# A change to a kernel

A Trainium2 kernel in raw Bass. Each change is traced through the code before it is run; then its result is given, and at the end why.

## The inputs

From the reference program:

~~~python
kernel_name = 'mk_audio_tower_d1_tok_audfeat256_r4_fd8a9b'
~~~

The reference program's inputs, by name, type and shape:

~~~text
x: float32 [4, 750, 64]
L0_tok_W_qry: float32 [64, 64]
L0_tok_W_key: float32 [64, 64]
L0_tok_v: float32 [64]
L0_tok_b: float32 [64]
L0_attn_ln1_g: float32 [64]
L0_attn_ln1_b: float32 [64]
L0_attn_qkv_w: float32 [64, 192]
L0_attn_qkv_b: float32 [192]
L0_attn_bias_table: float32 [1023]
L0_attn_scale: float32 []
L0_attn_proj_w: float32 [64, 64]
L0_attn_proj_b: float32 [64]
L0_attn_ln2_g: float32 [64]
L0_attn_ln2_b: float32 [64]
L0_ffn_gate_w: float32 [64, 8]
L0_ffn_gate_b: float32 [8]
L0_ffn_W1: float32 [8, 64, 128]
L0_ffn_b1: float32 [8, 128]
L0_ffn_W2: float32 [8, 128, 64]
L0_ffn_b2: float32 [8, 64]
~~~

## The kernel

This version passes the check below. Parts that the changes do not touch are left out, as marked.

~~~python
from contextlib import ExitStack
import concourse.bass as bass
from concourse import mybir
ALU = mybir.AluOpType
ACT = mybir.ActivationFunctionType
AX = mybir.AxisListType
F32 = mybir.dt.float32
F32R = mybir.dt.float32r
B, L, C = 4, 750, 64
WIN = 9
NW = L - WIN + 1
P = 14 * WIN
NT = -(-NW // P)
NP = NT * P
HALF = NP // 2
TAIL = WIN - 1
GROUPS = NP // WIN + 1
TW = GROUPS * WIN
QKW = 776
H, E = 128, 8
EPS = 1e-5
BIG = 3.0e38
TABLE = 1023
EDGE = 96
NE = P - EDGE
LO = 32
RC = 3
TS = 3
MH = NW // 2
LEAD = 2 * NW - 2 - (TABLE - 1)
ZW = (NT - 1) * P + NW
GROUPS_T = P // WIN + 1
EXT = ZW + P
TALL = 72
VW = 32
PAIR = 2 * P
NX = (NT - 1) * WIN
GT = 3
NG = B * NT // GT
CWS = (NT - 1) * E + TALL
QE = E // 2
LAG, TURN = 6, 4
def at_least(eng, sem, value):
    if isinstance(value, int) and value <= 0:
        return
    eng.wait_ge(sem, value)
def by_slot(*batches):
    slots = {}
    for b, parts in enumerate(batches):
        for part, slot in enumerate(parts):
            slots.setdefault(slot, []).append((b, part))
    return slots
def audio_tower(nc, xrow, xcol, w_qry, w_key, tok_v, tok_b, ln1_g, ln1_b, qkv_w, qkv_b, rtable, scale,
                proj_w, proj_b, ln2_g, ln2_b, gate_w, gate_b, w1, b1, w2, b2, out):
    with ExitStack() as ctx:
        def sb(name, shape, dt=F32):
            return ctx.enter_context(nc.sbuf_tensor(name, shape, dt))
        def sem(name):
            return ctx.enter_context(nc.semaphore(name))
        ps = ctx.enter_context(nc.psum_tensor("ps", [128, 8, 512], F32))
        table_ext = nc.dram_tensor("table_ext", (EXT,), F32)
        gate_rows = nc.dram_tensor("gate_rows", (B * E * NP,), F32)
        def f32(t):
            return t.bitcast(F32)
# ... lines 65 to 74 left out
        qkc = sb("qkc", [128, 2])
        wqkv = sb("wqkv", [128, 3 * C])
        wqk = sb("wqk", [128, 2, 2, C])
        wqk_h, wqk_l = sb("wqk_h", [128, 2, 2 * C], F32R), sb("wqk_l", [128, 2, 2 * C], F32R)
        bvc, tvc = sb("bvc", [C, 1]), sb("tvc", [C, 1])
        wvt = sb("wvt", [C, C])
        wproj = sb("wproj", [C, C])
        fmean = sb("fmean", [128, 2])
        wvp = sb("wvp", [128, C])
# ... lines 84 to 139 left out
        RG = 8
# ... lines 141 to 147 left out
        wq_in, wk_in, tokb_in, tokv_in = sem("wq_in"), sem("wk_in"), sem("tokb_in"), sem("tokv_in")
        xrow_in, attw_in, foldw_in, ffnw_in = sem("xrow_in"), sem("attw_in"), sem("foldw_in"), sem("ffnw_in")
        ext_out, hankel_in, stored = sem("ext_out"), sem("hankel_in"), sem("stored")
        pad_set, blank_set, ident_set, const_set, edge_set, mask_step, fold_prep = (
            sem("pad_set"), sem("blank_set"), sem("ident_set"), sem("const_set"), sem("edge_set"),
            sem("mask_step"), sem("fold_prep"))
        prep_dve, prep_mm, prep_act = sem("prep_dve"), sem("prep_mm"), sem("prep_act")
        qk_mm, k_ev, q_ev = sem("qk_mm"), sem("k_ev"), sem("q_ev")
        sum_dve, f_mm = sem("sum_dve"), sem("f_mm")
# ... lines 157 to 170 left out
        q_mm, q_out, s_mm, s_max, p_done = (sem("q_mm"), sem("q_out"), sem("s_mm"),
                                               sem("s_max"), sem("p_done"))
# ... lines 173 to 185 left out
        TOKW, ATTW, FOLDW, FFNW = 2 * 16, 12 * 16, 2 * 16, 11 * 16
        REST = L - (NT - 1) * P
        KCH = 2 * (WIN // RC)
        KC = 2 * B * E
        block = ctx.enter_context(nc.Block())
        S0 = B * NT
        def x(*slots):
            return tuple(S0 + n for n in slots)
        PE_POST = by_slot((15.5, 16, 16.5, 19.5, 20.5), (21, 21.5, 22.5) + x(3, 5), x(7, 9, 11, 18, 20), x(22, 24, 27, 34, 36))
        ACT_POST = by_slot((16, 16, 18, 20, 21), (21, 22, 23) + x(4, 6), x(8, 10, 13, 19, 21), x(23, 25, 29, 35, 37))
        DVE_POST = by_slot((9,) * 3 + (11,) * 5 + (13,) + (17,) * 4 + (18,) * 6 + (19,) * 7,
# ... lines 197 to 199 left out
        POOL_POST = by_slot((9, 12), (15, 19), (22,) + x(2), x(5, 13))
        SECOND = {1: "rows", 2: "keys", 3: "queries"}
        HALVES = {n: n - 4 for n in range(4, 16)}
        VALUES = {4: 1, 10: 2, 13: 3}
        UP = (6, 4, 6, 4)
        OUT = (1, 5, 7, 7)
        def high_copies(u):
            return 4 * (u // 6) + min(u % 6 + 1, 4)
        def low_copies(u):
            return 4 * (u // 6) + (min(u % 6 + 1, 2) if u % 6 < 4 else u % 6 - 1)
        def tanhs_until(k, r):
            return RC * k + r + 1
        assert all(sum(p[0] == b for ps in DVE_POST.values() for p in ps) == 26 for b in range(B))
        def halves(bank, rows=128):
            return ps[0:rows, bank:bank + 2, 0:HALF]
        def cols(t):
            return t.rearrange("p (h n) -> p h n", h=2)
        @block.sync
        def _(sp):
            def col(t):
                return t.rearrange("(c a) -> c a", a=1)
            sp.wait_ge(pad_set, 1)
            sp.dma_start(xT[:, 0, 0:L], xcol[0]).then_inc(x_in[0], 16)
            sp.wait_ge(blank_set, 1)
            for hf in range(2):
                rows = slice(C * hf, C * hf + C)
                sp.dma_start(wk2[rows, rows], w_key).then_inc(wk_in, 16)
            sp.dma_start(xT[:, 1, 0:L], xcol[1]).then_inc(x_in[1], 16)
            for hf in range(2):
                rows = slice(C * hf, C * hf + C)
                sp.dma_start(gcol[rows, :], col(ln1_g)).then_inc(attw_in, 16)
                sp.dma_start(wqkv[rows, :], qkv_w).then_inc(attw_in, 16)
                sp.dma_start(bcol[rows, :], col(ln1_b)).then_inc(attw_in, 16)
                for n in range(2):
                    sp.dma_start(qkb[rows, n:n + 1], col(qkv_b[C * n:C * n + C])).then_inc(attw_in, 16)
            sp.wait_ge(pad_set, 2)
            for b in range(B):
                j, hf = b // 2, b % 2
                sp.dma_start(xr[0:P, j, 0:NT - 1, hf, :],
                             xrow[b, 0:(NT - 1) * P, :].rearrange("(i p) c -> p i c", p=P)).then_inc(xrow_in, 16)
                sp.dma_start(xr[0:REST, j, NT - 1, hf, :], xrow[b, (NT - 1) * P:L, :]).then_inc(xrow_in, 16)
            sp.dma_start(bass.AP(table_ext, 0, [[1, LEAD], [1, 1]]),
                         bass.AP(rtable.tensor, 0, [[0, LEAD], [1, 1]])).then_inc(ext_out, 16)
            sp.dma_start(table_ext.ap()[LEAD:LEAD + TABLE], rtable).then_inc(ext_out, 16)
            rest = EXT - LEAD - TABLE
            sp.dma_start(table_ext.ap()[LEAD + TABLE:EXT], rtable[0:rest]).then_inc(ext_out, 16)
            for b in range(B):
                for first, row, n in ((1, 0, 3), (2, 3, 2)):
                    sp.dma_start(x_next[WIN * row:WIN * (row + n), b, :],
                                 bass.AP(xrow.tensor, (b * L + first * P) * C, [[PAIR * C, n], [C, WIN], [1, C]])
                                 ).then_inc(xnext_in, 16)
            sp.dma_start(bvc[:, :], col(qkv_b[2 * C:3 * C])).then_inc(attw_in, 16)
            sp.dma_start(wproj[:, :], proj_w).then_inc(attw_in, 16)
            sp.dma_start(scalec[:, :], bass.AP(scale.tensor, 0, [[0, 128], [1, 1]])).then_inc(foldw_in, 16)
            sp.dma_start(projb[:, 0, :], bass.AP(proj_b.tensor, 0, [[0, P], [1, C]])).then_inc(foldw_in, 16)
            for dst, src, n in ((g2b, ln2_g, C), (b2b, ln2_b, C), (gateb, gate_b, E)):
                sp.dma_start(dst[:, 0, :], bass.AP(src.tensor, 0, [[0, P], [1, n]])).then_inc(ffnw_in, 16)
            sp.wait_ge(ext_out, 48)
            sp.dma_start(hankel[:, :], bass.AP(table_ext, 0, [[1, P], [1, ZW]])).then_inc(hankel_in, 16)
            for hf in range(2):
                rows = slice(C * hf, C * hf + C)
                sp.dma_start(gatew[rows, :], gate_w).then_inc(ffnw_in, 16)
                sp.dma_start(w1s[rows, :, :], w1.rearrange("e c h -> c e h")).then_inc(ffnw_in, 16)
            sp.dma_start(b1s[:, :], b1).then_inc(ffnw_in, 16)
            sp.dma_start(w2s[:, :, :], w2.rearrange("e h c -> h e c")).then_inc(ffnw_in, 16)
            for hf in range(2):
                sp.dma_start(b2c[C * hf:C * hf + C, :], b2.rearrange("(j h) c -> h c j", h=2)[hf],
                             allow_slow_non_contiguous=True).then_inc(ffnw_in, 16)
            def gates(b):
                for h in range(2):
                    sp.wait_ge(cw_h, 2 * b + h + 1)
                    sp.dma_start(bass.AP(gate_rows, b * E * NP + HALF * h, [[NP, E], [1, HALF]]),
                                 frow[LO * h:LO * h + E, :]).then_inc(gate_out[h], 16)
                if b == 1:
                    sp.wait_ge(s_mm, 2 * NT)
                if b >= 2:
                    sp.wait_ge(yg_done, E * (b - 1))
                for h in range(2):
                    sp.wait_ge(gate_out[h], 16 * (b + 1))
                    for hf in range(2):
                        sp.dma_start(gb[b % 2][C * hf:C * hf + C, :, HALF * h:HALF * h + HALF],
                                     bass.AP(gate_rows, (b * E + hf) * NP + HALF * h,
                                             [[0, C], [2 * NP, QE], [1, HALF]])).then_inc(gate_in[b % 2][h], 16)
            gates(0)
# ... lines 284 to 292 left out
        def add_window(eng, k, r):
            j, res = k // (WIN // RC), RC * (k % (WIN // RC)) + r
            q = qbuf[:, j, res:res + TW].rearrange("p (g i) -> p g i", i=WIN)
            key = kbuf[:, j, res:res + TW].rearrange("p (g i) -> p g i", i=WIN)[:, :, 0:1]
            return eng.tensor_tensor(ts[:, k % TS, r, :].rearrange("p (g i) -> p g i", i=WIN), q,
                                     key.to_broadcast([128, GROUPS, WIN]), ALU.add)
# ... lines 299 to 337 left out
            def first_power(g, w):
                pool.wait_ge(ln1_var, g + 1)
                return nc.gpsimd.tensor_tensor(w[:, 5, :], w[:, 4, :], half_neg[:, 0:w.shape[2]], ALU.pow)
            def normalize(b):
                w = ln[:, b // 2, :, NT * (b % 2):NT * (b % 2) + NT]
                pool.wait_ge(ln1_pow, (0, 3, 4, 4)[b])
                at_least(pool, n1_pool, b - 1)
                nc.gpsimd.tensor_tensor(off_mean[:, :, :], h0[:, b, :, :],
                                        w[:, 0, :].unsqueeze(2).to_broadcast([P, NT, C]), ALU.add).then_inc(n1_off, 1)
                pool.wait_ge(n1_off, b)
                if b >= 2:
                    pool.wait_ge(hT_mm, b - 1)
                nc.gpsimd.tensor_tensor(n1[:, b % 2, :, :, :], off_mean[:, :, :].unsqueeze(2).to_broadcast([P, NT, 2, C]),
                                        w[:, 5, :].unsqueeze(2).unsqueeze(3).to_broadcast([P, NT, 2, C]),
                                        ALU.mult).then_inc(n1_pool, 1)
# ... lines 353 to 371 left out
            def link(ins):
                links[0] += 1
                ins.then_inc(pool_chain, 1)
                pool.wait_ge(pool_chain, links[0])
            def post(b, part):
                def wide(t):
                    return t[:, :, :].to_broadcast([P, NT, C])
                def rows(t):
                    return t.unsqueeze(2).to_broadcast([P, NT, C])
# ... lines 381 to 391 left out
            def gather(p):
                n, q = p // QE, p % QE
                pool.wait_ge(yg_done, p + 1)
                if q > 1:
                    pool.wait_ge(yg_chain, (QE - 2) * n + q - 1)
                ins = nc.gpsimd.tensor_tensor(yg[n % 2][:, 0, :], yg[n % 2][:, 0, :], yg[n % 2][:, q, :], ALU.add)
                ins.then_inc(y_acc if q == QE - 1 else yg_chain, 1)
# ... lines 399 to 405 left out
        def _(dve):
# ... lines 407 to 418 left out
            def spread_v():
                dve.wait_ge(tokv_in, TOKW)
                nc.vector.tensor_copy(bass.AP(v9, 0, [[WIN * VW, 128], [VW + 1, WIN], [WIN, 2]]),
                                      v2[:, :].unsqueeze(1).to_broadcast([128, WIN, 2])).then_inc(prep_dve, 2)
            def queries():
                dve.wait_ge(qk_mm, 1)
                dve.wait_ge(tokb_in, TOKW)
                nc.vector.tensor_scalar(cols(qbuf[:, 0, 4:4 + NP]), halves(6), tokb[:, 0:1], None,
                                        ALU.add).then_inc(q_ev, 1)
            def weights():
                dve.wait_ge(attw_in, ATTW)
                w = wqkv[:, 0:2 * C].rearrange("p (n c) -> p n c", n=2).unsqueeze(2).to_broadcast([128, 2, 2, C])
                nc.vector.tensor_scalar(wqk[:, :, :, :], w, gcol[:, 0:1], None, ALU.mult).then_inc(prep_dve, 1)
                centred(wproj[:, :], fmean[0:C, 0:1], 1)
            def weights_split():
                flat_w = wqk[:, :, :, :].rearrange("p n d c -> p n (d c)")
                dve.wait_ge(prep_dve, 3)
                nc.vector.tensor_copy(wqk_h[:, :, :], flat_w).then_inc(prep_dve, 1)
                dve.wait_ge(prep_dve, 8)
                nc.vector.tensor_tensor(wqk_l[:, :, :], flat_w, f32(wqk_h[:, :, :]),
                                        ALU.subtract).then_inc(prep_dve, 1)
            def centred(t, mean, steps):
                nc.vector.tensor_reduce(mean, t, AX.X, ALU.add).then_inc(fold_prep, 1)
                dve.wait_ge(fold_prep, steps)
                nc.vector.scalar_tensor_tensor(out=t, in0=mean.to_broadcast([t.shape[0], C]), scalar=-1.0 / C, in1=t,
                                               op0=ALU.mult, op1=ALU.add).then_inc(fold_prep, 1)
            def weights_out():
                dve.wait_ge(prep_mm, 3)
                dve.wait_ge(prep_act, 1)
                nc.vector.tensor_tensor(qkc[:, :], ps[:, 3, 0:2], qkb[:, :], ALU.add).then_inc(prep_dve, 1)
                nc.vector.tensor_tensor(tvc[:, :], ps[0:C, 3, 2:3], bvc[:, :], ALU.add).then_inc(prep_dve, 1)
            def values_folded():
                dve.wait_ge(prep_mm, 4)
                dve.wait_ge(foldw_in, FOLDW)
                centred(projb[:, 0, :], fmean[0:P, 1:2], 3)
                dve.wait_ge(fold_prep, 4)
                nc.vector.tensor_scalar(wvp[:, :], ps[:, 6, 128:128 + C], gcol[:, 0:1], scalec[:, 0:1], ALU.mult,
                                        ALU.mult).then_inc(prep_dve, 1)
                nc.vector.scalar_tensor_tensor(out=projb[:, 0, :], in0=ps[0:P, 6, 256:256 + C],
                                               scalar=scalec[0:P, 0:1], in1=projb[:, 0, :], op0=ALU.mult,
                                               op1=ALU.add).then_inc(prep_dve, 1)
            def window_softmax(j):
                f = ps[0:P, 4, 0:NT * VW].rearrange("p (u m) -> p u m", m=VW)[:, :, 0:2 * WIN]\
                    .rearrange("p u (b r) -> p u b r", b=2)
                m = mx[:, j, :].rearrange("p (u b) -> p u b", b=2)
                dve.wait_ge(fT_mm, j + 1)
                nc.vector.tensor_reduce(m, f, AX.X, ALU.max).then_inc(smax_chain, 1)
                dve.wait_ge(smax_chain, 3 * j + 1)
                nc.vector.tensor_tensor(es[:, j, :, :].rearrange("p (u b) r -> p u b r", b=2), f,
                                        m.unsqueeze(3).to_broadcast([P, NT, 2, WIN]), ALU.subtract).then_inc(shifted, 1)
            def window_weights(b):
                j, h = b // 2, b % 2
                dve.wait_ge(wexp, j + 1)
                if b == 0:
                    dve.wait_ge(const_set, 1)
                at_least(dve, awT_mm, b - 1)
                e = es[:, j, :, :].rearrange("p (u b) r -> p b u r", b=2)[:, h, :, :]
                groups = P // WIN
                nc.vector.tensor_tensor(
                    aw[:, :, :].rearrange("p (u b) (g r) -> p b u g r", b=2, r=WIN)[:, h, :, :, :],
                    e.unsqueeze(2).to_broadcast([P, NT, groups, WIN]),
                    band[:, 0:groups, :].unsqueeze(1).to_broadcast([P, NT, groups, WIN]), ALU.mult)
                nc.vector.tensor_tensor(
                    aw_next[EDGE:P, h, :].rearrange("p (u r) -> p u r", r=WIN), e[EDGE:P],
                    band[EDGE:P, groups, :].unsqueeze(1).to_broadcast([NE, NT, WIN]), ALU.mult).then_inc(aw_done, 1)
            def window_sums(j):
                nc.vector.tensor_reduce(mx[:, j, :], es[:, j, :, :], AX.X, ALU.add).then_inc(smax_chain, 1)
                dve.wait_ge(smax_chain, 3 * j + 2)
                nc.vector.reciprocal(rs[:, j, :], mx[:, j, :]).then_inc(smax_chain, 1)
                dve.wait_ge(smax_chain, 3 * j + 3)
            def add_chunk(k, *parts):
                j = k // (WIN // RC)
                dve.wait_ge(k_ev, j + 1)
                dve.wait_ge(q_ev, j + 1)
                at_least(dve, f_mm, k - TS + 1)
                for r in parts or range(RC):
                    add_window(nc.vector, k, r).then_inc(sum_dve, 1)
# ... lines 496 to 513 left out
            def ln1_link(ins):
                lc[0] += 1
                ins.then_inc(ln1_chain, 1)
                dve.wait_ge(ln1_chain, lc[0])
            def first_rows(b):
                j, hf = b // 2, b % 2
                dve.wait_ge(tok_mm, b + 1)
                o = ps[0:P, OUT[b], 0:NT * C].rearrange("p (g k c) -> p g k c", k=2, c=C)
                r = rs[:, j, :].rearrange("p (k g b) -> p b g k", k=2, b=2)[:, hf, :, :].unsqueeze(3)\
                    .to_broadcast([P, NT // 2, 2, C])
                nc.vector.tensor_tensor(h0[:, b, :, :].rearrange("p (g k) c -> p g k c", k=2), o, r,
                                        ALU.mult).then_inc(h0_out, 1)
            def first_moments(b, count):
                dve.wait_ge(h0_out, b + count)
                at = slice(NT * (b % 2), NT * (b % 2) + NT * count)
                rows = h0[:, b:b + count, :, :].rearrange("p b i c -> p (b i) c")
                for part in range(5):
                    ins = row_moments(part, ln1_link, rows, st[:, b // 2, at, :], ln[:, b // 2, :, at],
                                      (1.0 + EPS) / C, EPS * EPS)
                ins.then_inc(ln1_var, 1)
            def first_normalize():
                dve.wait_ge(ln1_pow, 2)
                for i in range(NT):
                    ins = nc.vector.tensor_scalar(n1[:, 0, i, :, :], h0[:, 0, i, :].unsqueeze(1).to_broadcast([P, 2, C]),
                                                  ln[:, 0, 5, i:i + 1], ln[:, 0, 6, i:i + 1], ALU.mult, ALU.add)
                ins.then_inc(n1_first, 1)
            def values_biased(b):
                dve.wait_ge(v_mm, b + 1)
                if b == 0:
                    dve.wait_ge(prep_dve, 7)
                v = ps[0:P, 6, 0:NT * C].rearrange("p (i c) -> p i c", c=C)
                nc.vector.tensor_tensor(vals[:, b, :, :], v, projb[:, :, :].to_broadcast([P, NT, C]),
                                        ALU.add).then_inc(v_ev, 1)
            def queries_out(b):
                dve.wait_ge(q_mm, b + 1)
                nc.vector.tensor_scalar(cols(qS[b]), halves((0, 6)[b]), qkc[:, 0:1], None, ALU.add).then_inc(q_out, 1)
            def half_split(u):
                b, kind, h = 2 + u // 6, u % 6 // 2, u % 2
                c = slice(HALF * h, HALF * h + HALF)
                if kind == 0:
                    dve.wait_ge(half_h, high_copies(u))
                    ins = nc.vector.tensor_tensor(hS[C:128, b - 2, c], ps[C:128, 7, 0:HALF], f32(hS[C:128, b - 2, c]),
                                                  ALU.subtract)
                if kind == 1:
                    return
                if kind == 2:
                    dve.wait_ge(half_mm, u + 1)
                    ins = nc.vector.tensor_scalar(qS[b][:, c], ps[:, 7, 0:HALF], qkc[:, 0:1], None, ALU.add)
                ins.then_inc(half_l, 1)
            queries()
            add_chunk(0)
            spread_v()
            add_chunk(1)
            add_chunk(2)
            add_chunk(3)
            window_softmax(0)
            window_weights(0)
            window_sums(0)
            window_weights(1)
            nc.vector.memset(pr[:, :, NW:NP], 0.0).then_inc(edge_set, 1)
            add_chunk(4)
            first_rows(0)
            first_moments(0, 1)
            add_chunk(5, 0)
            weights()
            first_normalize()
            add_chunk(5, 1, 2)
            weights_out()
            first_rows(1)
            window_softmax(1)
            window_weights(2)
            window_sums(1)
            queries_out(0)
            window_weights(3)
            dve.wait_ge(ident_set, 1)
            nc.vector.tensor_tensor(fold[:, :], ident[:, 0:C], ident[:, C:2 * C], ALU.add).then_inc(fold_set, 1)
            dve.wait_ge(hankel_in, 16)
            def scores(n):
                i = n % NT
                dve.wait_ge(s_mm, n + 1)
                at_least(dve, p_done, n - 1)
                bias = bass.AP(hankel, P * i + NW - 1, [[ZW, P], [-MH, 2], [-1, MH]])
                s = bass.AP(ps, 2 * (i % 2) * 512, [[8 * 512, P], [513, 2], [1, MH]])
                nc.vector.tensor_tensor_reduce(
                    out=sc[:, i % 2, :].rearrange("p (h m) -> p h m", h=2), in0=s, in1=bias, scale=-1.0, scalar=BIG,
                    op0=ALU.add, op1=ALU.min, accum_out=nmax[:, i % 2:i % 2 + 1]).then_inc(s_max, 1)
            def weight_sums(g):
                tiles = slice(GT * (g % 2), GT * (g % 2) + GT)
                dve.wait_ge(p_done, GT * g + GT)
                nc.vector.scalar_tensor_tensor(out=rq[:, g // 2 % 2, tiles], in0=rsum[:, tiles], scalar=C * EPS,
                                               in1=rsum[:, tiles], op0=ALU.mult, op1=ALU.mult).then_inc(rq_done, 1)
            def attention_out(g):
                b = g // 2
                tiles = slice(GT * (g % 2), GT * (g % 2) + GT)
                dve.wait_ge(o_mm, g + 1)
                at_least(dve, h1_done, b - 1)
                nc.vector.tensor_copy(ob[:, b % 2, tiles, :],
                                      ps[0:P, 6, 0:GT * C].rearrange("p (i c) -> p i c", c=C)).then_inc(o_read, 1)
            links = [0]
            def post(b, part):
                def link(ins):
                    links[0] += 1
                    return ins.then_inc(post_dve, 1)
                def wide(t):
                    return t.unsqueeze(2).to_broadcast([P, NT, E])
# ... lines 619 to 654 left out
                    dve.wait_ge(lg_shift, b + 1)
                    link(nc.vector.scalar_tensor_tensor(out=eq, in0=lg, scalar=0.0, in1=rk, op0=ALU.is_equal,
                                                        op1=ALU.mult))
                elif part in (13, 19):
                    link(nc.vector.tensor_reduce(first, eq, AX.X, ALU.max))
                elif part == 14:
                    link(nc.vector.tensor_tensor(s1, eq, wide(first), ALU.is_equal))
                elif part == 15:
                    link(nc.vector.scalar_tensor_tensor(out=l2, in0=s1, scalar=-BIG, in1=lg, op0=ALU.mult, op1=ALU.add))
                elif part == 16:
                    link(nc.vector.tensor_reduce(second, l2, AX.X, ALU.max))
                elif part == 17:
                    link(nc.vector.tensor_tensor(eq, l2, wide(second), ALU.is_equal))
                elif part == 18:
                    link(nc.vector.tensor_tensor(eq, eq, rk, ALU.mult))
                elif part == 20:
                    link(nc.vector.tensor_tensor(s2, eq, wide(first), ALU.is_equal))
                elif part == 21:
                    link(nc.vector.tensor_tensor(s1, s1, s2, ALU.add))
                elif part == 22:
                    dve.wait_ge(lg_exp, b + 1)
                    link(nc.vector.tensor_reduce(total, ex, AX.X, ALU.add))
                elif part == 23:
                    link(nc.vector.reciprocal(total, total))
                elif part == 24:
                    link(nc.vector.tensor_tensor(ex, ex, wide(total), ALU.mult))
                else:
                    at_least(dve, cwT_mm, 2 * b)
                    nc.vector.tensor_tensor(cws[:, 0:NT * E].rearrange("p (i e) -> p i e", e=E), s1, ex,
                                            ALU.mult).then_inc(cw_done, 1)
            scores(0)
            first_moments(1, 1)
            scores(1)
            first_rows(2)
            values_folded()
            for n in range(B * NT):
                if n >= GT and n % GT == 0:
                    weight_sums(n // GT - 1)
                if n + 2 < B * NT:
                    scores(n + 2)
                if n == 0:
                    first_rows(3)
                    values_biased(0)
                if n == 1:
                    first_moments(2, 2)
                    weights_split()
                if n in VALUES:
                    values_biased(VALUES[n])
                if SECOND.get(n) == "queries":
                    queries_out(1)
                if n in HALVES:
                    half_split(HALVES[n])
                if n >= 2 * GT and n % GT == 0:
                    attention_out(n // GT - 2)
                for b, part in DVE_POST.get(n, ()):
                    post(b, part)
            weight_sums(NG - 1)
            def gated(p):
                n, q = p // QE, p % QE
                b, hf = n // 2, n % 2
                dve.wait_ge(down_mm, 2 * p + 2)
                if q == 0:
                    dve.wait_ge(gate_in[b % 2][hf], 32 * (b // 2 + 1))
                    at_least(dve, yT_mm, n - 1)
                nc.vector.scalar_tensor_tensor(out=yg[n % 2][:, q, :], in0=ps[:, 4 + p % 2, 0:HALF],
                                               scalar=b2c[:, q:q + 1], in1=gb[b % 2][:, q, HALF * hf:HALF * hf + HALF],
                                               op0=ALU.add, op1=ALU.mult).then_inc(yg_done, 1)
            def y_down(n):
                b, hf = n // 2, n % 2
                tiles = slice(3 * hf, 3 * hf + 3)
                dve.wait_ge(yT_mm, n + 1)
                y = ps[0:P, 6, 0:3 * C].rearrange("p (t c) -> p t c", c=C)
                nc.vector.tensor_tensor(yo[:, b, tiles, :], y, h1[:, b, tiles, :], ALU.add).then_inc(y_sum, 1)
# ... lines 728 to 739 left out
        def _(act):
            def col(t):
                return t.rearrange("(c a) -> c a", a=1)
            act.wait_ge(blank_set, 1)
# ... lines 744 to 746 left out
            for hf in range(2):
                act.dma_start(tokb[C * hf:C * hf + C, :], col(tok_b)).then_inc(tokb_in, 16)
            for hf in range(2):
                act.dma_start(v2[C * hf:C * hf + C, hf:hf + 1], col(tok_v)).then_inc(tokv_in, 16)
            def keys(j):
                act.wait_ge(qk_mm, 2 * j + 2)
                if j == 0:
                    act.wait_ge(edge_set, 1)
                nc.scalar.activation(cols(kbuf[:, j, 0:NP]), halves(4), ACT.Copy).then_inc(k_ev, 1)
            def queries():
                act.wait_ge(qk_mm, 3)
                act.wait_ge(tokb_in, TOKW)
                nc.scalar.activation(cols(qbuf[:, 1, 4:4 + NP]), halves(6), ACT.Identity,
                                     bias=tokb[:, 0:1]).then_inc(q_ev, 1)
            def tanhs(k, lo=0, hi=RC):
                for r in range(lo, hi):
                    act.wait_ge(sum_dve, RC * k + r + 1)
                    t = ts[:, k % TS, r, :]
                    nc.scalar.activation(t, t, ACT.Tanh).then_inc(tanh_w, 1)
            def window_exp(j):
                act.wait_ge(shifted, j + 1)
                nc.scalar.activation(es[:, j, :, :], es[:, j, :, :], ACT.Exp).then_inc(wexp, 1)
            def scores_out(j):
                act.wait_ge(f_mm, (j + 1) * (WIN // RC))
                at_least(act, fT_mm, j)
                nc.scalar.activation(frow[0:3 * VW, 0:PAIR], ps[0:3 * VW, 2 * j, 0:PAIR], ACT.Copy).then_inc(f_copied, 1)
            keys(0)
            queries()
            keys(1)
            def weights_up(b):
                act.wait_ge(awT_mm, b + 1)
                at_least(act, tok_mm, b - 1)
                t, n = UP[b], b % 2
                nc.scalar.activation(awT[:, n, :, :].rearrange("p (h i) n -> p h (i n)", h=2), halves(t, P), ACT.Copy)
                nc.scalar.activation(awE[0:NX, n, EDGE:P], ps[0:NX, t, HALF:HALF + NE], ACT.Copy).then_inc(awT_ev, 1)
            def rows_out(b):
                act.wait_ge(hT_mm, b + 1)
                nc.scalar.activation(cols(hF[:, b, :]), halves((0, 6)[b]), ACT.Copy).then_inc(hF_ev, 1)
            def keys_out(b):
                act.wait_ge(k_mm, b + 1)
                nc.scalar.activation(cols(kS[:, b, :]), halves(6), ACT.Identity,
                                     bias=qkc[:, 1:2]).then_inc(k_out, 1)
            def half_high(u):
                b, kind, h = 2 + u // 6, u % 6 // 2, u % 2
                c = slice(HALF * h, HALF * h + HALF)
                if kind == 2:
                    return
                act.wait_ge(half_mm, u + 1)
                if kind == 0:
                    ins = nc.scalar.activation(hS[:, b - 2, c], ps[:, 7, 0:HALF], ACT.Copy)
                if kind == 1:
                    ins = nc.scalar.activation(kS[:, b, c], ps[:, 7, 0:HALF], ACT.Identity, bias=qkc[:, 1:2])
                ins.then_inc(half_h, 1)
            tanhs(0)
            tanhs(1)
            act.wait_ge(prep_mm, 3)
            nc.scalar.activation(wvt[:, :], ps[0:C, 3, 64:64 + C], ACT.Copy).then_inc(prep_act, 1)
            tanhs(2)
            scores_out(0)
            tanhs(3, 0, 1)
            window_exp(0)
            tanhs(3, 1, 3)
            weights_up(0)
            weights_up(1)
            tanhs(4)
            tanhs(5)
            scores_out(1)
            rows_out(0)
            window_exp(1)
            act.wait_ge(prep_dve, 5)
            keys_out(0)
            weights_up(2)
            weights_up(3)
            def probs(n):
                b, i = n // NT, n % NT
                act.wait_ge(s_max, n + 1)
                at_least(act, pT_mm, 2 * (n - 1))
                if i % 3 == 0:
                    at_least(act, rq_done, 2 * (b - 1) + i // 3 + 1)
                nc.scalar.activation(pr[:, i % 2, 0:NW], sc[:, i % 2, :], ACT.Exp, bias=nmax[:, i % 2:i % 2 + 1],
                                     scale=-1.0, accum_out=rsum[:, i:i + 1]).then_inc(p_done, 1)
            def probs_out(n):
                g, t = n // GT, n % GT
                at_least(act, pv_mm, g - 1)
                for h in range(2):
                    act.wait_ge(pT_mm, 2 * n + h + 1)
                    nc.scalar.activation(pT[:, g % 2, 3 * h:3 * h + 3, t, :],
                                         ps[0:P, 4 + h, 0:HALF].rearrange("p (m n) -> p m n", n=P),
                                         ACT.Copy).then_inc(pT_ev, 1)
            def sums_out(g):
                act.wait_ge(pv_mm, g + 1)
                at_least(act, o_mm, g)
                nc.scalar.activation(oT[:, :], ps[:, 4 if g == NG - 1 else 6, 0:GT * P], ACT.Copy).then_inc(oT_ev, 1)
            def post(b, part):
                if part < 2:
                    h = part
                    act.wait_ge(n3T_mm, 2 * b + h + 1)
                    nc.scalar.activation(nS[:, b, HALF * h:HALF * h + HALF], ps[:, 7, 0:HALF],
                                         ACT.Copy).then_inc(nS_ev, 1)
                if part == 2:
                    act.wait_ge(lg_shift, b + 1)
                    nc.scalar.activation(pt[:, 1, :, :], pt[:, 0, :, :], ACT.Exp).then_inc(lg_exp, 1)
                if part in (3, 4):
                    h = part - 3
                    act.wait_ge(cwT_mm, 2 * b + h + 1)
                    at_least(act, gate_out[h], 16 * b)
                    nc.scalar.activation(frow[LO * h:LO * h + E, :], ps[0:E, 7, 0:HALF], ACT.Copy).then_inc(cw_h, 1)
            probs(0)
            for n in range(B * NT):
# ... lines 856 to 878 left out
        def _(pe):
            mm, tp = nc.tensor.matmul, nc.tensor.transpose
            def split_mm(o, pairs, start=True, stop=True):
                for n, (a, b) in enumerate(pairs):
                    ins = mm(o, a, b, start=start and n == 0, stop=stop and n == len(pairs) - 1)
                return ins
            def keys_queries(j):
                pe.wait_ge(x_in[j], 16)
                for w, bank, loaded, free in ((wq2, 6, wq_in, q_ev), (wk2, 4, wk_in, k_ev)):
                    pe.wait_ge(loaded, TOKW)
                    at_least(pe, free, j)
                    for h in range(2):
                        ins = mm(ps[:, bank + h, 0:HALF], w[:, :], xT[:, j, HALF * h:HALF * h + HALF],
                                 start=True, stop=True)
                    ins.then_inc(qk_mm, 1)
            def weights():
                pe.wait_ge(attw_in, ATTW)
                pe.wait_ge(ident_set, 1)
                w = wqkv[0:C, 0:2 * C].rearrange("p (n c) -> p n c", n=2)
                for n in range(2):
                    for half in (slice(0, C), slice(C, 128)):
                        ins = mm(ps[half, 3, n:n + 1], w[:, n, :], bcol[0:C, :], start=True, stop=True)
                    ins.then_inc(prep_mm, 1)
                mm(ps[0:C, 3, 2:3], wqkv[0:C, 2 * C:3 * C], bcol[0:C, :], start=True, stop=True)
                tp(ps[0:C, 3, 64:64 + C], wqkv[0:C, 2 * C:3 * C], ident[0:C, 0:C]).then_inc(prep_mm, 1)
            def value_weights():
                pe.wait_ge(prep_act, 1)
                pe.wait_ge(prep_dve, 5)
                pe.wait_ge(fold_prep, 2)
                for half in (slice(0, C), slice(C, 128)):
                    ins = mm(ps[half, 6, 128:128 + C], wvt[:, :], wproj[:, :], start=True, stop=True)
                mm(ps[0:P, 6, 256:256 + C], tvc[:, 0:1].to_broadcast([C, P]), wproj[:, :],
                   start=True, stop=True).then_inc(prep_mm, 1)
            def window_scores(k):
                j, q = k // (WIN // RC), k % (WIN // RC)
                if k == 0:
                    pe.wait_ge(prep_dve, 2)
                for r in range(RC):
                    res = RC * q + r
                    pe.wait_ge(tanh_w, tanhs_until(k, r))
                    for g in range(3):
                        c0 = PAIR * g + TAIL - res
                        ins = mm(ps[VW * g:VW * g + VW, 2 * j, 0:PAIR], v9[:, res, :], ts[:, k % TS, r, c0:c0 + PAIR],
                                 start=res == 0, stop=res == WIN - 1)
                ins.then_inc(f_mm, 1)
            def window_rows(j):
                pe.wait_ge(f_copied, j + 1)
                if j == 0:
                    pe.wait_ge(k_ev, 2)
                at_least(pe, shifted, j)
                for i in range(2):
                    ins = tp(ps[0:P, 4, 3 * VW * i:3 * VW * i + 3 * VW], frow[0:3 * VW, P * i:P * i + P],
                             ident[0:3 * VW, 0:3 * VW])
                ins.then_inc(fT_mm, 1)
            def stay_warm(bank, n):
                for _ in range(n):
                    mm(ps[:, bank, 0:HALF], ident[:, :], xT[:, 0, 0:HALF], start=True, stop=True)
            def window_up(b):
                j, hf = b // 2, b % 2
                pe.wait_ge(aw_done, b + 1)
                if b == 0:
                    pe.wait_ge(q_ev, 2)
                if b == 2:
                    pe.wait_ge(k_out, 1)
                if b == 3:
                    pe.wait_ge(h0_out, 2)
                at_least(pe, awT_ev, b - 1)
                t = UP[b]
                def tile(i):
                    return 2 * (3 * (i % 2) + i // 2) + hf
                for i in range(NT):
                    tp(ps[0:P, t + i // 3, P * (i % 3):P * (i % 3) + P], aw[:, tile(i), 0:P], ident[0:P, 0:P])
                tp(ps[0:NX, t, HALF:HALF + NE], aw_next[EDGE:P, hf, 0:NX], ident[EDGE:P, EDGE:P]).then_inc(awT_mm, 1)
            def window_out(b):
                j, hf = b // 2, b % 2
                pe.wait_ge(awT_ev, b + 1)
                if b == 0:
                    pe.wait_ge(xrow_in, 2 * B * 16)
                if b == 3:
                    pe.wait_ge(h0_out, 3)
                for i in range(NT):
                    mm(ps[0:P, OUT[b], C * i:C * i + C], awT[:, hf, i, :], xr[0:P, j, i, hf, :], start=i == 0,
                       stop=False)
                pe.wait_ge(xE_set, b + 1)
                mm(ps[0:P, OUT[b], 0:(NT - 1) * C], awE[:, hf, :], xE[:, b, 0:NT - 1, :].rearrange("p i c -> p (i c)"),
                   start=False, stop=True).then_inc(tok_mm, 1)
            def rows_up(b):
                t = (0, 6)[b]
                if b == 0:
                    pe.wait_ge(f_copied, 1)
                    pe.wait_ge(h0_out, 1)
                    pe.wait_ge(n1_first, 1)
                else:
                    pe.wait_ge(v_ev, 1)
                    pe.wait_ge(h0_out, B)
                    pe.wait_ge(n1_pool, 1)
                for i in range(NT):
                    ins = tp(ps[:, t + i // 3, P * (i % 3):P * (i % 3) + P],
                             n1[:, b % 2, i, :, :].rearrange("p d c -> p (d c)"), ident[0:P, 0:P])
                ins.then_inc(hT_mm, 1)
            def project(b, n, bank):
                for h in range(2):
                    rows = slice(C * h, C * h + C)
                    ins = mm(ps[:, bank + h, 0:HALF], wqk[rows, n, :, :].rearrange("p d c -> p (d c)"),
                             hF[rows, b, HALF * h:HALF * h + HALF], start=True, stop=True)
                ins.then_inc((q_mm, k_mm)[n], 1)
            def keys(b):
                pe.wait_ge(hF_ev, b + 1)
                if b == 0:
                    pe.wait_ge(prep_dve, 3)
                project(b, 1, 6)
            def queries(b):
                if b == 1:
                    pe.wait_ge(k_out, 2)
                project(b, 0, (0, 6)[b])
            def value_rows(b):
                if b == 0:
                    pe.wait_ge(prep_dve, 7)
                if b == 1:
                    pe.wait_ge(q_out, 2)
# ... lines 999 to 1002 left out
                    tile = slice(P * i, P * i + P)
                    if b < 2:
                        x, w = hF[0:C, b, tile], wvp[0:C, :]
                    else:
                        x, w = f32(hS[:, b - 2, tile]), wvp[:, :]
                    ins = mm(ps[0:P, 6, C * i:C * i + C], x, w, start=True, stop=True)
                ins.then_inc(v_mm, 1)
            def half_step(u):
                b, kind, h = 2 + u // 6, u % 6 // 2, u % 2
                if u == 0:
                    pe.wait_ge(q_out, 2)
                    pe.wait_ge(prep_dve, 9)
                if u > 0:
                    pe.wait_ge(*((half_h, high_copies(u - 1)) if (u - 1) % 6 in (2, 3) else (half_l, low_copies(u - 1))))
                if kind == 0:
                    pe.wait_ge(n1_pool, b)
                    for i in range(3):
                        ins = tp(ps[:, 7, P * i:P * i + P],
                                 n1[:, b % 2, 3 * h + i, :, :].rearrange("p d c -> p (d c)"), ident[0:P, 0:P])
                else:
                    n, x = 2 - kind, hS[:, b - 2, HALF * h:HALF * h + HALF]
                    ins = split_mm(ps[:, 7, 0:HALF], [(wqk_h[:, n, :], x), (wqk_l[:, n, :], x)])
                ins.then_inc(half_mm, 1)
            pe.wait_ge(ident_set, 1)
            for _ in range(8):
                mm(ps[:, 0, 0:128], ident[:, :], ident[:, :], start=True, stop=True)
            keys_queries(0)
            keys_queries(1)
            stay_warm(1, 2)
            window_scores(0)
            stay_warm(1, 1)
            weights()
            window_scores(1)
            stay_warm(1, 1)
            window_scores(2)
            window_rows(0)
            stay_warm(1, 2)
            window_scores(3)
            window_up(0)
            window_up(1)
            window_out(0)
            window_out(1)
            window_scores(4)
            window_scores(5)
            window_rows(1)
            rows_up(0)
            keys(0)
            queries(0)
            window_up(2)
            def scores(n):
                b, i = n // NT, n % NT
                at_least(pe, s_max, n - 1)
                if i == 0 and b < 2:
                    pe.wait_ge(k_out, b + 1)
                    pe.wait_ge(q_out, b + 1)
                if n == 1:
                    pe.wait_ge(f_copied, 2)
                if i == 0 and b >= 2:
                    pe.wait_ge(half_l, low_copies(6 * (b - 1) - 1))
                for h in range(2):
                    rows = slice(C * h, C * h + C)
                    ins = mm(ps[0:P, 2 * (i % 2) + h, 0:MH + 1], qS[b][rows, P * i:P * i + P],
                             kS[rows, b, (MH - 1) * h:(MH - 1) * h + MH + 1], start=True, stop=True)
                ins.then_inc(s_mm, 1)
            def probs_up(n):
                i = n
                pe.wait_ge(p_done, n + 1)
                if n == 0:
                    pe.wait_ge(awT_ev, B)
                    pe.wait_ge(edge_set, 2)
                at_least(pe, pT_ev, 2 * n)
                for m in range(NT):
                    ins = tp(ps[0:P, 4 + m // 3, P * (m % 3):P * (m % 3) + P], pr[:, i % 2, P * m:P * m + P],
                             ident[0:P, 0:P])
                    if m % 3 == 2:
                        ins.then_inc(pT_mm, 1)
            def values(g, *pairs):
                b = g // 2
                pe.wait_ge(pT_ev, 2 * GT * (g + 1))
                bank = 4 if g == NG - 1 else 6
# ... lines 1083 to 1092 left out
            def values_rows(g):
                pe.wait_ge(oT_ev, g + 1)
                if g == 0:
                    pe.wait_ge(fold_set, 1)
                if g == NG - 1:
                    pe.wait_ge(o_read, g)
                for t in range(GT):
                    ins = mm(ps[0:P, 6, C * t:C * t + C], oT[:, P * t:P * t + P], fold[:, :], start=True, stop=True)
                ins.then_inc(o_mm, 1)
            last_post = []
            def post(b, step):
                if not last_post:
                    pe.wait_ge(half_l, low_copies(11))
                if last_post:
                    c, s = last_post[-1]
                    pe.wait_ge(*((nS_ev, 2 * c + s + 1), (nS_ev, 2 * c + s + 1), (lg_read, c + 1), (cw_h, 2 * c + s - 2),
                                 (cw_h, 2 * c + s - 2))[s])
                last_post.append((b, step))
                if step < 2:
                    pe.wait_ge(n3_done, b + 1)
                    for i in range(3):
                        ins = tp(ps[:, 7, P * i:P * i + P],
                                 n3[b][:, 3 * step + i, :, :].rearrange("p d c -> p (d c)"), ident[0:P, 0:P])
                    ins.then_inc(n3T_mm, 1)
                elif step == 2:
                    pe.wait_ge(nS_ev, 2 * b + 2)
                    if b == 0:
                        pe.wait_ge(ffnw_in, FFNW)
                    for i in range(NT):
                        ins = mm(ps[0:P, 7, E * i:E * i + E], nS[0:C, b, P * i:P * i + P], gatew[0:C, :], start=True,
                                 stop=True)
                    ins.then_inc(lg_mm, 1)
                else:
                    pe.wait_ge(cw_done, b + 1)
                    for i in range(3):
                        c0 = E * (3 * (step - 3) + i)
                        ins = tp(ps[0:TALL, 7, P * i:P * i + P], cws[:, c0:c0 + TALL], ident[0:P, 0:P])
                    ins.then_inc(cwT_mm, 1)
            scores(0)
            window_up(3)
            window_out(2)
            value_weights()
            scores(1)
            for n in range(B * NT):
                probs_up(n)
                if n + 2 < B * NT:
                    scores(n + 2)
                if n == 0:
                    window_out(3)
                    value_rows(0)
                if n in SECOND:
                    {"rows": rows_up, "keys": keys, "queries": queries}[SECOND[n]](1)
                if n in VALUES:
                    value_rows(VALUES[n])
                if n in HALVES:
                    half_step(HALVES[n])
                for b, step in PE_POST.get(n - 0.5, ()):
                    post(b, step)
                if n % GT == 0 and n >= 2 * GT:
                    values_rows(n // GT - 2)
                if n % GT == 1 and n > GT:
                    values(n // GT - 1, 0)
                if n % GT == 2 and n > GT:
                    values(n // GT - 1, 1, 2)
                for b, step in PE_POST.get(n, ()):
                    post(b, step)
            def up(k):
                n, e = k // E, k % E
                b, hf = n // 2, n % 2
                rows = slice(C * (e % 2), C * (e % 2) + C)
                at_least(pe, gelu_done, k - 3)
                mm(ps[:, k % 4, 0:HALF], w1s[rows, e, :], nS[rows, b, HALF * hf:HALF * hf + HALF], start=True,
                   stop=True).then_inc(up_mm, 1)
            def down(k):
                pe.wait_ge(gelu_done, k + 1)
                if k % 2 == 0:
                    at_least(pe, yg_done, k // 2 - 1)
                side = C * (k % 2)
                mm(ps[side:side + C, 4 + k // 2 % 2, 0:HALF], w2s[:, k % E, :], ge[:, k % RG, :], start=True,
                   stop=True).then_inc(down_mm, 1)
            def y_rows(n):
                pe.wait_ge(y_acc, n + 1)
                at_least(pe, y_sum, n)
                for t in range(3):
                    ins = mm(ps[0:P, 6, C * t:C * t + C], yg[n % 2][:, 0, P * t:P * t + P], fold[:, :], start=True,
                             stop=True)
                ins.then_inc(yT_mm, 1)
# ... lines 1180 to 1198 left out
_INS = ['x', 'x_columns', 'L0_tok_W_qry', 'L0_tok_W_key', 'L0_tok_v', 'L0_tok_b', 'L0_attn_ln1_g', 'L0_attn_ln1_b',
# ... lines 1200 to 1202 left out
def kernel(**inputs):
# ... lines 1204 to 1208 left out
    for name in _INS:
# ... lines 1210 to 1220 left out
        args.append(nc.dram_tensor(f"in_{name}", a.shape, mybir.dt.from_np(a.dtype), kind="ExternalInput").ap())
    args.append(nc.dram_tensor("out_0", (B, NW, C), F32, kind="ExternalOutput").ap())
# ... lines 1223 to 1226 left out
~~~

## The check

Each version is built for the chip and then run in the instruction-level simulator with its race detector on. The run must end, and the outputs must be finite and agree with the reference within bounds. A version can fail by a data race, a semaphore race, a deadlock, NaN or inf, wrong values, a read of memory that it has not written, or a refusal by the build. The simulator fills memory that was never written with NaN and refuses most reads of bytes that still belong to an earlier tile.

## Change 1, to the kernel above

~~~diff
--- before.py
+++ after.py
@@ -232,6 +232,8 @@
                 sp.dma_start(bcol[rows, :], col(ln1_b)).then_inc(attw_in, 16)
                 for n in range(2):
                     sp.dma_start(qkb[rows, n:n + 1], col(qkv_b[C * n:C * n + C])).then_inc(attw_in, 16)
+            sp.dma_start(bvc[:, :], col(qkv_b[2 * C:3 * C])).then_inc(attw_in, 16)
+            sp.dma_start(wproj[:, :], proj_w).then_inc(attw_in, 16)
             sp.wait_ge(pad_set, 2)
             for b in range(B):
                 j, hf = b // 2, b % 2
@@ -248,8 +250,6 @@
                     sp.dma_start(x_next[WIN * row:WIN * (row + n), b, :],
                                  bass.AP(xrow.tensor, (b * L + first * P) * C, [[PAIR * C, n], [C, WIN], [1, C]])
                                  ).then_inc(xnext_in, 16)
-            sp.dma_start(bvc[:, :], col(qkv_b[2 * C:3 * C])).then_inc(attw_in, 16)
-            sp.dma_start(wproj[:, :], proj_w).then_inc(attw_in, 16)
             sp.dma_start(scalec[:, :], bass.AP(scale.tensor, 0, [[0, 128], [1, 1]])).then_inc(foldw_in, 16)
             sp.dma_start(projb[:, 0, :], bass.AP(proj_b.tensor, 0, [[0, P], [1, C]])).then_inc(foldw_in, 16)
             for dst, src, n in ((g2b, ln2_g, C), (b2b, ln2_b, C), (gateb, gate_b, E)):
@@ -546,6 +546,7 @@
                                         ALU.add).then_inc(v_ev, 1)
             def queries_out(b):
                 dve.wait_ge(q_mm, b + 1)
+                dve.wait_ge(prep_dve, 5)
                 nc.vector.tensor_scalar(cols(qS[b]), halves((0, 6)[b]), qkc[:, 0:1], None, ALU.add).then_inc(q_out, 1)
             def half_split(u):
                 b, kind, h = 2 + u // 6, u % 6 // 2, u % 2
@@ -577,14 +578,10 @@
             add_chunk(5, 0)
             weights()
             first_normalize()
+            weights_out()
             add_chunk(5, 1, 2)
-            weights_out()
+            queries_out(0)
             first_rows(1)
-            window_softmax(1)
-            window_weights(2)
-            window_sums(1)
-            queries_out(0)
-            window_weights(3)
             dve.wait_ge(ident_set, 1)
             nc.vector.tensor_tensor(fold[:, :], ident[:, 0:C], ident[:, C:2 * C], ALU.add).then_inc(fold_set, 1)
             dve.wait_ge(hankel_in, 16)
@@ -683,6 +680,10 @@
                     nc.vector.tensor_tensor(cws[:, 0:NT * E].rearrange("p (i e) -> p i e", e=E), s1, ex,
                                             ALU.mult).then_inc(cw_done, 1)
             scores(0)
+            window_softmax(1)
+            window_weights(2)
+            window_sums(1)
+            window_weights(3)
             first_moments(1, 1)
             scores(1)
             first_rows(2)
@@ -799,8 +800,6 @@
                 ins.then_inc(half_h, 1)
             tanhs(0)
             tanhs(1)
-            act.wait_ge(prep_mm, 3)
-            nc.scalar.activation(wvt[:, :], ps[0:C, 3, 64:64 + C], ACT.Copy).then_inc(prep_act, 1)
             tanhs(2)
             scores_out(0)
             tanhs(3, 0, 1)
@@ -808,13 +807,17 @@
             tanhs(3, 1, 3)
             weights_up(0)
             weights_up(1)
+            act.wait_ge(prep_mm, 3)
+            nc.scalar.activation(wvt[:, :], ps[0:C, 3, 64:64 + C], ACT.Copy).then_inc(prep_act, 1)
             tanhs(4)
-            tanhs(5)
-            scores_out(1)
+            tanhs(5, 0, 1)
             rows_out(0)
-            window_exp(1)
+            tanhs(5, 1, 2)
             act.wait_ge(prep_dve, 5)
             keys_out(0)
+            tanhs(5, 2, 3)
+            scores_out(1)
+            window_exp(1)
             weights_up(2)
             weights_up(3)
             def probs(n):
@@ -1031,10 +1034,10 @@
             stay_warm(1, 2)
             window_scores(0)
             stay_warm(1, 1)
-            weights()
             window_scores(1)
             stay_warm(1, 1)
             window_scores(2)
+            weights()
             window_rows(0)
             stay_warm(1, 2)
             window_scores(3)
@@ -1043,12 +1046,11 @@
             window_out(0)
             window_out(1)
             window_scores(4)
-            window_scores(5)
-            window_rows(1)
             rows_up(0)
             keys(0)
             queries(0)
-            window_up(2)
+            window_scores(5)
+            window_rows(1)
             def scores(n):
                 b, i = n // NT, n % NT
                 at_least(pe, s_max, n - 1)
@@ -1129,6 +1131,7 @@
                         ins = tp(ps[0:TALL, 7, P * i:P * i + P], cws[:, c0:c0 + TALL], ident[0:P, 0:P])
                     ins.then_inc(cwT_mm, 1)
             scores(0)
+            window_up(2)
             window_up(3)
             window_out(2)
             value_weights()
~~~

### Trace

1. Hunks in order.
   - SP: the `bvc` and `wproj` loads (`attw_in`) move before `wait_ge(pad_set, 2)`.
   - DVE `queries_out` gains `wait_ge(prep_dve, 5)`.
   - DVE order: `weights_out` precedes `add_chunk(5, 1, 2)`, then `queries_out(0)` and `first_rows(1)`. The second softmax group follows `scores(0)`.
   - ACT: the `wvt` copy (bank 3) moves after `weights_up(1)`. `tanhs(5)` is split around `rows_out(0)` and `keys_out(0)`, and `scores_out(1)` and `window_exp(1)` follow.
   - PE: `weights()` comes after `window_scores(2)`. `rows_up(0)`, `keys(0)`, `queries(0)` precede `window_scores(5)` and `window_rows(1)`. `window_up(2)` follows `scores(0)`.

2. `attw_in`: the loop issues 2 × 5 = 10 loads, plus 2, so 12 × 16 = 192 = `ATTW`. Every printed consumer waits for the full total, so reordering cannot give an early pass. Both destinations are written whole.

3. Does PE `weights()` stall a later engine? It waits on `attw_in` and `ident_set` only, and raises `prep_mm` to 2 in the loop and 3 at the transpose. ACT reads bank 3 after `prep_mm` 3, then DVE `weights_out` waits for `prep_mm` 3 and `prep_act` 1, so the two readers of bank 3 are ordered. The next PE writer there is `scores(1)`, after `value_weights` waited for `prep_act` 1 and `prep_dve` 5.

4. Cycle search, PE against ACT and DVE. DVE `add_chunk(5, 0)` needs `f_mm` 3, given by `window_scores(2)`, and makes `sum_dve` 16. ACT copies `wvt` before `tanhs(4)`, so `weights_out` can proceed. `first_normalize` feeds `n1_first`, then PE `rows_up(0)`. ACT `tanhs(5, 0, 1)` needs 16, then `rows_out(0)` needs `hT_mm` 1. `tanhs(5, 1, 2)` needs `sum_dve` 17, issued after `weights_out`. `keys_out(0)` needs `k_mm` 1, from `hF_ev` 1, and `prep_dve` 5. None waits on a later item.

5. Next link: the third tanh takes 18 and gives `tanh_w` 18. PE `window_scores(5)` raises `f_mm` to 6, ACT `scores_out(1)` raises `f_copied` to 2, and PE `window_rows(1)` raises `fT_mm` to 2. PE `scores(0)` needs `k_out` 1 and `q_out` 1. `queries_out(0)` now precedes the softmax and needs only `q_mm` 1 and `prep_dve` 5. DVE `scores(0)` receives `s_mm` 1, then softmax(1) receives `fT_mm` 2. ACT `window_exp(1)` gets `shifted` 2, and DVE gets `wexp` 2. `window_up(2)` waits for `aw_done` 3 and stands after PE `scores(0)`. Keeping it earlier would have closed a cycle; here it does not.

6. Banks 0 and 1. `rows_up(0)` waits for `f_copied` 1 (bank 0 read) and `h0_out` 1 (bank 1 read). `queries(0)` overwrites after `keys(0)` waited for `hF_ev` 1. `scores(0)` overwrites after `q_out` 1.

7. Banks 6 and 7: `keys(0)` follows `window_out(0)`, which waited for `awT_ev` 1. `window_up(2)` waits for `k_out` 1. `window_out(2)` writes bank 7 only after `awT_ev` 3, and `value_weights` then uses bank 6.

8. Banks 4 and 5: `window_rows(1)` writes bank 4, whose `weights_up(1)` read was covered by `awT_ev` 2. DVE `first_rows(1)` may read bank 5 meanwhile, a different bank. `window_up(3)` waits for `aw_done` 4, hence `shifted` 2, and for `h0_out` 2.

9. Does the bank 2 accumulation survive the interleaving? Steps 3 to 5 start only at `res == 0`. The inserted matmuls target banks 0, 1, 6 and 7. The Trainium skill's PSUM page limits a `first_mm` clear to its own bank and quadrants, so the sums stay. `scores(1)` waits for `f_copied` 2 before taking bank 2.

10. Same-engine read: `qkc` is written by `weights_out` and read by `queries_out(0)`. The Trainium skill's Vector page says the DRAIN does not make this safe. Counts are 2 (`spread_v`), 3 (`weights`), 4 and 5 (`weights_out`). The added wait at 5 covers the write. For `queries_out(1)` it is already met.

11. Buffers: `frow` rewrite waits for `fT_mm` 1. `awT` slot 0 waits for `tok_mm` 1, slot 1 for 2. `aw` rewrites wait for `awT_mm` 1 and 2. `first_rows(1)` uses `rs` for j = 0, finished by `window_sums(0)`; `first_rows(2)` still follows `window_sums(1)`. `ts` slot 2 is rewritten after `f_mm` 3.

12. The declarations of `qS`, `kS`, `hF`, `sc` and much Pool code are left out. Earlier writes to `qS[0]`, `kS` and `hF` would matter if these shared bytes with tanh buffers; no printed line shows that. `row_moments`, parts of `value_rows` and `values` are also unseen.

13. Weighing: no printed access or wait fails. The riskiest new access is the `qkc` read in the earlier `queries_out(0)`, closed by `dve.wait_ge(prep_dve, 5)`. The forecast is a pass, with residual risk in unseen storage sharing.

Verdict before the run: it passes the check (chance of passing: 82 in 100).

### Result

The version passed the check.

## Why change 1 passed

A near version failed with a data race:

~~~text
RaceCondition: Single-core race (core 0)
READ(qkc) without proper synchronization with prior op WRITE(qkc) which is DVE instruction #62, but this READ is only synchronized with DVE instructions through #61.
Prior Instruction I-448 : DVE TensorTensor wait:S[prep_act]>=1 out=[dt.float32@qkc_set:[[2, 128], [1, 2]]] in=[dt.float32@ps_set+1536:[[4096, 128], [1, 2]], dt.float32@qkb_set:[[2, 128], [1, 2]]] op=AluOpType.add  update:S[prep_dve]++1
[cut]
~~~

From that version to this one:

~~~diff
--- before.py
+++ after.py
@@ -547,4 +547,5 @@
             def queries_out(b):
                 dve.wait_ge(q_mm, b + 1)
+                dve.wait_ge(prep_dve, 5)
                 nc.vector.tensor_scalar(cols(qS[b]), halves((0, 6)[b]), qkc[:, 0:1], None, ALU.add).then_inc(q_out, 1)
             def half_split(u):
~~~

The change could most easily have broken at `qkc`. `weights_out()` writes it on the Vector engine, and `queries_out(0)` reads it there as a per-partition scalar.

In the passing kernel, `window_softmax(1)` and `window_sums(1)` stood between them. Their `dve.wait_ge(smax_chain, ...)` waits at 4, 5 and 6 are met by Vector instructions issued after the write, which likely covered it. The change removes them from that gap.

What remains does not cover the write. `add_chunk(5, 1, 2)` waits on `k_ev`, `q_ev` and `f_mm` 3. `q_mm` 1 leads back through `hF_ev` and `hT_mm` to `n1_first`, signalled by the last instruction of `first_normalize()`, just before `weights_out()`. The near version's message fits: the read is synchronized "through #61", while the write of `qkc` is #62.

The only differing line is `dve.wait_ge(prep_dve, 5)`. `spread_v` adds 2, `weights` 1 and `weights_out` 2, so 5 cannot be reached without the `qkc` write.

The deciding rule is in the message and on the skill's Vector page: queue order does not make a same-engine read after a write safe. The page reports stale per-partition scalars on trn2 for consecutive operations, and says one intervening Vector operation removes the effect. Here the two additions of `add_chunk(5, 1, 2)` stand between, so the failure shown is the checker's; this pair on a chip is not run.

The trace in hindsight. The forecast was right. Step 10 decided it: the counts 2, 3, 4 and 5 recount correctly, and the near version's race is on the pair it names. It did not name the `smax_chain` waits that the move took out of the gap.

The cycle search of steps 4 and 5 recounts: `sum_dve` 16, 17, 18, then `f_mm` 6, `f_copied` 2, `fT_mm` 2. The pass agrees with it, and with the bank checks of steps 6 to 9. Step 12's doubt about shared storage rested on left-out declarations; the checker found no such fault in this run, though the layout stays unprinted.

To carry over. When blocks are moved out from between a Vector write and a later Vector read of the same bytes, check which of their semaphore waits covered the write, and trace whether the reader's remaining waits reach that write or stop at the instruction before it.
